# A change to a kernel

A Trainium2 kernel in Tile for eight cores. Each change is traced through the code before it is run; then its result is given, and at the end why.

## The inputs

From the reference program:

~~~python
kernel_name = 'mk_adaln_d1_jaxref_r8_7c14a1'
~~~

The reference program's inputs, by name, type and shape, before any split over the cores:

~~~text
L0_attn_x: bfloat16 [8, 512, 128]
L0_attn_A: bfloat16 [64, 64]
L0_attn_Bw: bfloat16 [64, 128]
L0_attn_Bb: bfloat16 [64]
L0_attn_Cw: bfloat16 [128, 64]
L0_attn_Cb: bfloat16 [128]
L0_attn_Dw: bfloat16 [128, 128]
L0_attn_Db: bfloat16 [128]
L0_attn_W_ih: bfloat16 [384, 128]
L0_attn_b_ih: bfloat16 [384]
L0_attn_W_hh: bfloat16 [384, 128]
L0_attn_b_hh: bfloat16 [384]
L0_attn_proj_w: bfloat16 [128, 128]
L0_attn_proj_b: bfloat16 [128]
L0_attn_gate_w: bfloat16 [2, 128]
L0_attn_gate_b: bfloat16 [2]
L0_ffn_gate_w: bfloat16 [8, 128]
L0_ffn_w1: bfloat16 [8, 128, 512]
L0_ffn_b1: bfloat16 [8, 512]
L0_ffn_w2: bfloat16 [8, 512, 128]
L0_ffn_b2: bfloat16 [8, 128]
L0_c: bfloat16 [8, 128]
L0_wmod: bfloat16 [128, 768]
~~~

## The kernel

This version passes the check below. Lines that stand in the diff are not repeated here, as marked.

~~~python
from contextlib import ExitStack
from concourse import mybir
import concourse.bass as bass
from concourse.masks import make_identity
F32 = mybir.dt.float32
BF = mybir.dt.bfloat16
F16 = mybir.dt.float16
I32 = mybir.dt.int32
# ... lines 9 to 25 stand in the diff
    nc = tc.nc
    out = outs[0]
    g = lambda n: ins["L0_attn_" + n]
    te, ve, se, gp, sy = nc.tensor, nc.vector, nc.scalar, nc.gpsimd, nc.sync
    with ExitStack() as ctx:
        cp = ctx.enter_context(tc.tile_pool(name="const", bufs=1))
        wk = ctx.enter_context(tc.tile_pool(name="work", bufs=2))
        pp = ctx.enter_context(tc.tile_pool(name="psum", bufs=1, space=bass.MemoryType.PSUM))
        def bank(tag, shape, dt=F32):
            return pp.tile(shape, dt, name=tag, tag=tag)
        def toks(i, off=0):
            lo = off + 256 * (i // 2) + i % 2
            return slice(lo, lo + 255, 2)
        def load(eng, name, shape, src):
            t = cp.tile(shape, BF, name=name)
# ... lines 41 to 62 stand in the diff
        sgw = load(sy, "sgw", [2, D], g("gate_w")[:, :])
        cbr = load(sy, "cbr", [1, D], g("Cb")[:].unsqueeze(0))
        dbr = load(sy, "dbr", [1, D], g("Db")[:].unsqueeze(0))
        pbr = load(sy, "pbr", [1, D], g("proj_b")[:].unsqueeze(0))
        gbr = load(sy, "gbr", [1, 2], g("gate_b")[:].unsqueeze(0))
        fgw = load(sy, "fgw", [8, D], ins["L0_ffn_gate_w"][:, :])
        b1r = load(sy, "b1r", [32, D], ins["L0_ffn_b1"][:, :].rearrange("e (c p) -> (e c) p", p=128))
# ... lines 70 to 75 stand in the diff
        gp.tensor_copy(idh[:], idb[:])
        atb = cp.tile([128, 128], BF, name="atb")
# ... lines 78 to 90 stand in the diff
        whhT = cp.tile([128, 3, D], BF, name="whhT")
        bwT = cp.tile([128, 64], BF, name="bwT")
        cwT = cp.tile([128, D], F16, name="cwT")
        dwT = cp.tile([128, D], F16, name="dwT")
        pwT = cp.tile([128, D], F16, name="pwT")
        gwT = cp.tile([128, 2], BF, name="gwT")
        fgT = cp.tile([128, 8], F32, name="fgT")
# ... lines 98 to 105 stand in the diff
        b2g = cp.tile([8, D], F16, name="b2g")
        S = cp.tile([128, 256], F16, name="S")
        Sw = cp.tile([128, NJ], F16, name="Sw")
        Shi = cp.tile([128, 256], BF, name="Shi")
# ... lines 110 to 316 stand in the diff
            te.matmul(pb[:], bwT[:], hT[:], start=True, stop=True)
            ve.tensor_scalar(bxf[:], pb[:], bcol[0:64, 4:5], None, ALU.add)
            atf = fb.tile([64, 64], F32, name="atf")
# ... lines 320 to 325 stand in the diff
            ve.memset(hr[:], 0.0)
            Sf = fb.tile([64, T], F32, name="Sf")
# ... lines 328 to 335 stand in the diff
                te.matmul(pu[:], atf[:], hs[:], start=True, stop=True)
                pg = bank("X0", [128, 4])
                for k in range(3):
                    te.matmul(pg[:, k:k + 1], wf[:, k, :], hr[:], start=True, stop=True)
                se.activation(hs[:], pu[:], AF.Silu, bias=bx1[:])
                ve.tensor_copy(Sf[:, at], hs[:])
                pre = fb.tile([128, 3], F32, name="pre")
                ve.tensor_tensor(pre[:, 0:1], pg[:, 0:1], cin[:, 1:2], ALU.add)
                ve.tensor_tensor(pre[:, 1:2], pg[:, 1:2], cin[:, 2:3], ALU.add)
                ve.tensor_tensor(pre[:, 2:3], pg[:, 2:3], cin[:, 0:1], ALU.add)
                tg = fb.tile([128, 2], F32, name="tg")
                se.activation(tg[:], pre[:, 0:2], AF.Tanh, scale=0.5)
                nv = fb.tile([128, 1], F32, name="nv")
                ve.scalar_tensor_tensor(nv[:], tg[:, 0:1], 1.0, pre[:, 2:3], ALU.add, ALU.mult)
                nt = fb.tile([128, 1], F32, name="nt")
                se.activation(nt[:], nv[:], AF.Tanh, bias=cin[:, 3:4])
                zz = fb.tile([128, 1], F32, name="zz")
                ve.tensor_scalar(zz[:], tg[:, 1:2], 0.5, 0.5, ALU.mult, ALU.add)
                df = fb.tile([128, 1], F32, name="df")
                ve.tensor_tensor(df[:], hr[:], nt[:], ALU.subtract)
                ve.scalar_tensor_tensor(hr[:], df[:], zz[:], nt[:], ALU.mult, ALU.add)
                ve.tensor_copy(GL[:, bass.ds(t + 1, 1)], hr[:])
            fhi = fb.tile([64, T], BF, name="fhi")
            ve.tensor_copy(fhi[:], Sf[:])
            flo = fb.tile([64, T], BF, name="flo")
            ve.tensor_tensor(flo[:], Sf[:], fhi[:], ALU.subtract)
            for o, i_ in ((Shi, fhi), (Slo, flo)):
                ve.tensor_copy(o[0:64, :], i_[:, 0:256])
                sy.dma_start(out=o[64:128, :], in_=i_[:, 256:512])
        x1 = cp.tile([128, 4, D], F32, name="x1")
        xn2 = cp.tile([128, 4, D], F32, name="xn2")
        h2f = cp.tile([128, T], F32, name="h2f")
        h2b = cp.tile([128, T], BF, name="h2b")
        selw = cp.tile([128, 4, 8], F32, name="selw")
        sel16 = cp.tile([128, 4, 8], F16, name="sel16")
# ... lines 371 to 379 stand in the diff
        s2 = cp.tile([128, 4, 6], F32, name="s2")
# ... lines 381 to 386 stand in the diff
            te.matmul(y1[i // 2][:, i % 2, :], hT[:, toks(i)], dwT[:], start=False, stop=False, skip_group_check=True)
            te.matmul(y1[i // 2][:, i % 2, :], Shi[rows, i % 2:256:2], cwT[rows, :], start=False, stop=False, skip_group_check=True)
            te.matmul(y1[i // 2][:, i % 2, :], Slo[rows, i % 2:256:2], cwT[rows, :], start=False, stop=True, skip_group_check=True)
        t1s = cp.tile([128, 4, D], F32, name="t1s")
        for i in range(4):
            ve.scalar_tensor_tensor(t1s[:, i, :], y1[i // 2][:, i % 2, :], gx[:, i, 0:1], x[:, i, :], ALU.mult, ALU.add)
        for i in range(4):
            te.matmul(y2[:, i, :], GL[:, toks(i, 1)], pwT[:], start=False, stop=True, skip_group_check=True)
        h2p = [bank("X0", [128, 256]), bank("X1", [128, 256])]
        for hf in range(2):
            for i in (2 * hf, 2 * hf + 1):
                ve.scalar_tensor_tensor(x1[:, i, :], y2[:, i, :], gx[:, i, 1:2], t1s[:, i, :], ALU.mult, ALU.add)
# ... lines 399 to 406 stand in the diff
            sl = slice(hf * 256, hf * 256 + 256)
            se.activation(h2b[:, sl], h2p[hf][:], AF.Identity, bias=modc[:, 3:4], scale=modc[:, 2:3])
            ve.tensor_scalar(h2f[:, sl], h2p[hf][:], modc[:, 2:3], modc[:, 3:4], ALU.mult, ALU.add)
        def gating(hf):
            hh = slice(2 * hf, 2 * hf + 2)
# ... lines 412 to 418 stand in the diff
            mx, sm, ew, em = (t1_(q) for q in ("mx", "sm", "ew", "em"))
            dl, ex, eq, oh = (t8(q) for q in ("dl", "ex", "eq", "oh"))
            ve.tensor_reduce(mx[:], lp[:], AX.X, ALU.max)
            ve.tensor_tensor(dl[:], lp[:], bc(mx), ALU.subtract)
            se.activation(ex[:], dl[:], AF.Exp)
            ve.scalar_tensor_tensor(eq[:], dl[:], 0.0, w8[:].unsqueeze(1).to_broadcast([128, 2, 8]), ALU.is_ge, ALU.mult)
            ve.tensor_reduce(em[:], eq[:], AX.X, ALU.max)
            ve.tensor_tensor(oh[:], eq[:], bc(em), ALU.is_equal)
            ve.tensor_reduce(sm[:], ex[:], AX.X, ALU.add)
# ... lines 428 to 439 stand in the diff
        nev = [0]
        def expert(hf, e):
            sl = slice(hf * 256, hf * 256 + 256)
            hid = wk.tile([128, 4, 256], BF, name="hid", bufs=3)
            for c in range(4):
                u = bank(("X0", "X1", "X2", "s0", "s1")[nev[0] % 5], [128, 256])
                te.matmul(u[:], w1[:, e, c * D:(c + 1) * D], h2b[:, sl], start=True, stop=True)
                col = b1T[:, 4 * e + c:4 * e + c + 1]
                if nev[0] % 3 == 2:
                    ve.tensor_scalar(hid[:, c, :], u[:], col, 0.0, ALU.add, ALU.max)
# ... lines 450 to 456 stand in the diff
                    te.matmul(o[:, q, :], hid[:, c, q * D:(q + 1) * D], w2g[:, 4 * e + c, :], start=c == 0, stop=c == 3)
                dst = mine if e == 7 else acc
                ve.scalar_tensor_tensor(dst[:, i, :], o[:, q, :], selw[:, i, e:e + 1], acc[:, i, :], ALU.mult, ALU.add)
        for hf in range(2):
            gating(hf)
            for e in range(8):
                expert(hf, e)
            with tc.collective(replica_groups=[list(range(8))], shared_outs=[every[hf][:]], sems=1) as cc:
                (recv,) = cc.sems
                cc.remote_dma_broadcast_einops(every[hf][:], mine[:, 2 * hf:2 * hf + 2, :].rearrange("p n d -> p (n d)"),
                                               remote_sem=recv, repeat="R p f -> S p R f")
                cc.wait_inc(recv, 16, acquire=[every[hf][:]])
            sy.dma_start(out=out[:, hf * 256:hf * 256 + 256, :].rearrange("r (p n) d -> p r (n d)", p=128),
                         in_=every[hf][:])
~~~

## The check

Each version is built for the chip and then run in the instruction-level simulator with its race detector on. The run must end, and the outputs must be finite and agree with the reference within bounds. A version can fail by a data race, a semaphore race, a deadlock, NaN or inf, wrong values, a read of memory that it has not written, or a refusal by the build. The simulator fills memory that was never written with NaN and refuses most reads of bytes that still belong to an earlier tile. Tile gives a tile its slot at its first write; tiles of one tag take their slots in the order in which the code first writes them, while other ready work may be reordered; a deadlock over slots is found when the kernel is built.

## Change 1, to the kernel above

~~~diff
--- before.py
+++ after.py
@@ -9,17 +9,16 @@
 AF = mybir.ActivationFunctionType
 ALU = mybir.AluOpType
 AX = mybir.AxisListType
+ET = mybir.EngineType
 CORES = ("core_a", "core_b", "hbm")
 T = 512
 D = 128
-SEG = [(0, 172), (172, 172), (344, 168)]
-NG = 14
+NG = 13
 WU = 64
 C = 8
 NJ = 32
-TOL_G = 2.0 ** -6
-TOL_S = 2.0 ** -5
-NOK = 640
+TOL_G = 2.0 ** -5
+TOL_S = 2.0 ** -4
 def input_shard_spec():
     return {"L0_attn_x": (CORES, None, None), "L0_c": (CORES, None)}
 def kernel(tc, ins, outs):
@@ -41,22 +40,22 @@
             dst = t[:].rearrange("p (a b) d -> p a (b d)", b=2) if name == "x" else t[:]
             eng.dma_start(out=dst, in_=src)
             return t
-        x = load(sy, "x", [128, 4, D], ins["L0_attn_x"][0].rearrange("(a p b) d -> p a b d", p=128, b=2).rearrange("p a b d -> p a (b d)"))
-        ccol = load(se, "ccol", [128, 1], ins["L0_c"][0].unsqueeze(1))
-        wmod = load(gp, "wmod", [128, 768], ins["L0_wmod"][:, :])
-        wih = load(sy, "wih", [128, 3, D], g("W_ih")[:, :].rearrange("(c p) d -> p c d", p=128))
-        bih = load(se, "bih", [1, 384], g("b_ih")[:].unsqueeze(0))
-        whh = load(sy, "whh", [128, 3, D], g("W_hh")[:, :].rearrange("(c p) d -> p c d", p=128))
-        bhh = load(se, "bhh", [1, 384], g("b_hh")[:].unsqueeze(0))
         eps = cp.tile([128, 1], F32, name="eps")
         ve.memset(eps[:], 1e-5)
         tiny = cp.tile([128, 1], F32, name="tiny")
-        se.activation(tiny[:], eps[:], AF.Sqrt)
+        se.activation(tiny[:], eps[:], AF.Ln)
+        x = load(sy, "x", [128, 4, D], ins["L0_attn_x"][0].rearrange("(a p b) d -> p a b d", p=128, b=2).rearrange("p a b d -> p a (b d)"))
+        wmod = load(gp, "wmod", [128, 768], ins["L0_wmod"][:, :])
+        wih = load(se, "wih", [128, 3, D], g("W_ih")[:, :].rearrange("(c p) d -> p c d", p=128))
+        ccol = load(sy, "ccol", [128, 1], ins["L0_c"][0].unsqueeze(1))
+        whh = load(se, "whh", [128, 3, D], g("W_hh")[:, :].rearrange("(c p) d -> p c d", p=128))
+        bih = load(sy, "bih", [1, 384], g("b_ih")[:].unsqueeze(0))
+        bhh = load(sy, "bhh", [1, 384], g("b_hh")[:].unsqueeze(0))
+        sBw = load(sy, "sBw", [64, D], g("Bw")[:, :])
+        sA = load(sy, "sA", [64, 2, 64], g("A")[:, :].unsqueeze(1).to_broadcast([64, 2, 64]))
+        bbr = load(sy, "bbr", [1, 2, 64], g("Bb")[:].unsqueeze(0).unsqueeze(0).to_broadcast([1, 2, 64]))
         idb = cp.tile([128, 128], BF, name="idb")
         make_identity(nc, idb[:])
-        sA = load(sy, "sA", [64, 2, 64], g("A")[:, :].unsqueeze(1).to_broadcast([64, 2, 64]))
-        sBw = load(sy, "sBw", [64, D], g("Bw")[:, :])
-        bbr = load(sy, "bbr", [1, 2, 64], g("Bb")[:].unsqueeze(0).unsqueeze(0).to_broadcast([1, 2, 64]))
         sDw = load(sy, "sDw", [128, D], g("Dw")[:, :])
         sPw = load(sy, "sPw", [128, D], g("proj_w")[:, :])
         sCw = load(sy, "sCw", [128, 2, 64], g("Cw")[:, :].unsqueeze(1).to_broadcast([128, 2, 64]))
@@ -70,6 +69,8 @@
         b2r = load(sy, "b2r", [8, D], ins["L0_ffn_b2"][:, :])
         w2 = load(sy, "w2", [128, 32, D], ins["L0_ffn_w2"][:, :, :].rearrange("e (c p) h -> p (e c) h", p=128))
         w1 = load(sy, "w1", [128, 8, 512], ins["L0_ffn_w1"][:, :, :].rearrange("e h f -> h e f"))
+        order = tc.manual_schedule(engines={ET.PE, ET.Activation, ET.DVE, ET.Pool})
+        order.__enter__()
         ones = cp.tile([1, D], BF, name="ones")
         gp.memset(ones[:], 1.0)
         idh = cp.tile([128, 128], F16, name="idh")
@@ -78,13 +79,12 @@
         gp.memset(atb[:], 0.0)
         bxp = cp.tile([128, WU + 256], F16, name="bxp")
         gp.memset(bxp[0:64, 0:WU], 0.0)
-        G = [cp.tile([128, T + 1], F16, name=f"G{i}") for i in range(3)]
+        G = [cp.tile([128, T + 1], F16, name=f"G{i}") for i in range(2)]
         for t_ in G:
             gp.memset(t_[:, 0:1], 0.0)
-        GL = G[2]
-        IR = cp.tile([128, 2, T], F16, name="IR")
-        IZ = cp.tile([128, 2, T], F16, name="IZ")
-        zer = cp.tile([128, T], F16, name="zer")
+        GL = G[(NG - 1) % 2]
+        INJ = cp.tile([128, 4, 4, 128], F16, name="INJ")
+        zer = cp.tile([128, 4, 128], F16, name="zer")
         gp.memset(zer[:], 0.0)
         hT = cp.tile([128, T], F16, name="hT")
         wihT = cp.tile([128, 3, D], BF, name="wihT")
@@ -98,8 +98,8 @@
         b1T = cp.tile([128, 32], F32, name="b1T")
         modc = cp.tile([128, 4], F32, name="modc")
         bcol = cp.tile([128, 5], F32, name="bcol")
-        gaB = cp.tile([128, D], F32, name="gaB")
-        gbB = cp.tile([128, D], F32, name="gbB")
+        gab = cp.tile([128, 2, D], F32, name="gab")
+        gaB, gbB = gab[:, 0, :], gab[:, 1, :]
         gx = cp.tile([128, 4, 2], F32, name="gx")
         ybr = cp.tile([1, 2, D], F16, name="ybr")
         w2g = cp.tile([128, 32, D], BF, name="w2g")
@@ -110,207 +110,283 @@
         Slo = cp.tile([128, 256], BF, name="Slo")
         st = cp.tile([128, 4, 6], F32, name="st")
         mv = cp.tile([128, 4, 2], F32, name="mv")
+        sd = cp.tile([128, 4], F32, name="sd")
+        rs = cp.tile([128, 4], F32, name="rs")
+        xn = cp.tile([128, 4, D], F16, name="xn")
+        csb = cp.tile([128, 128], F16, name="csb")
+        cc_ = cp.tile([128, 3], F32, name="cc_")
         for i in range(4):
             ve.bn_stats(st[:, i, :], x[:, i, :])
+        ve.tensor_scalar(cc_[:, 0:1], ccol[:], -80.0, None, ALU.max)
+        for i in range(4):
             ve.bn_aggr(mv[:, i, :], st[:, i, :])
-        sd = cp.tile([128, 4], F32, name="sd")
-        se.activation(sd[:], mv[:, :, 1], AF.Sqrt, bias=eps[:])
-        rs = cp.tile([128, 4], F32, name="rs")
-        ve.reciprocal(rs[:], sd[:])
-        csb = cp.tile([128, 128], F16, name="csb")
-        se.activation(csb[:], ccol[:].to_broadcast([128, 128]), AF.Silu)
-        xn = cp.tile([128, 4, D], F16, name="xn")
-        for i in range(4):
-            ve.tensor_scalar(xn[:, i, :], x[:, i, :], mv[:, i, 0:1], rs[:, i:i + 1], ALU.subtract, ALU.mult)
+        se.activation(cc_[:, 1:2], cc_[:, 0:1], AF.Exp, scale=-1.0)
+        se.activation(sd[:], mv[:, :, 1], AF.Ln, bias=eps[:])
+        se.activation(rs[:], sd[:], AF.Exp, scale=-0.5)
+        ve.tensor_scalar(cc_[:, 1:2], cc_[:, 1:2], 1.0, None, ALU.add)
+        ve.reciprocal(cc_[:, 2:3], cc_[:, 1:2])
+        ve.tensor_scalar(csb[:], ccol[:].to_broadcast([128, 128]), cc_[:, 2:3], None, ALU.mult)
+        se.activation(tiny[:], eps[:], AF.Silu)
         mcp = bank("X0", [128, 16])
-        wtp = bank("X1", [128, 3, D], BF)
-        for k in range(3):
-            te.transpose(wtp[:, k, :], wih[:, k, :], idb[:])
-        ve.tensor_copy(wihT[:], wtp[:])
-        for k, j in enumerate((1, 0, 4, 3)):
-            te.matmul(mcp[:, k:k + 1], wmod[:, j * D:(j + 1) * D], csb[:, 0:1], start=True, stop=True)
+        wtp = bank("ZA", [128, 3, D], BF)
+        xtp = bank("ZB", [128, T], F16)
         for k in range(3):
             te.matmul(mcp[:, 4 + k:5 + k], bih[:, k * D:(k + 1) * D], ones[:, 0:1], start=True, stop=k == 2)
             if k < 2:
                 te.matmul(mcp[:, 4 + k:5 + k], bhh[:, k * D:(k + 1) * D], ones[:, 0:1], start=False, stop=True)
         te.matmul(mcp[:, 7:8], bhh[:, 256:384], ones[:, 0:1], start=True, stop=True)
+        for k in range(3):
+            te.transpose(wtp[:, k, :], wih[:, k, :], idb[:])
+        for k, j in enumerate((1, 0, 4, 3)):
+            te.matmul(mcp[:, k:k + 1], wmod[:, j * D:(j + 1) * D], csb[:, 0:1], start=True, stop=True)
         te.matmul(mcp[:, 8:9], bbr[:].rearrange("o a b -> o (a b)"), ones[:, 0:1], start=True, stop=True)
+        for i in range(4):
+            ve.tensor_scalar(xn[:, i, :], x[:, i, :], mv[:, i, 0:1], rs[:, i:i + 1], ALU.subtract, ALU.mult)
+            te.transpose(xtp[:, i * D:(i + 1) * D], xn[:, i, :], idh[:])
+        se.copy(wihT[:], wtp[:])
         ve.tensor_copy(modc[:], mcp[:, 0:4])
-        ve.tensor_scalar(modc[:, 0:4:2], mcp[:, 0:4:2], 1.0, None, ALU.add)
         ve.tensor_copy(bcol[:], mcp[:, 4:9])
-        ve.tensor_scalar(bcol[:, 3:4], mcp[:, 7:8], 0.5, None, ALU.mult)
-        xtp = bank("X2", [128, T], F16)
-        for i in range(4):
-            te.transpose(xtp[:, i * D:(i + 1) * D], xn[:, i, :], idh[:])
+        ve.tensor_scalar(modc[:, 0:4:2], modc[:, 0:4:2], 1.0, None, ALU.add)
+        ve.tensor_scalar(bcol[:, 3:4], bcol[:, 3:4], 0.5, None, ALU.mult)
         ile = lambda ap: ap.rearrange("d (q p) -> d p q", q=2)
         two = lambda ap: ap.rearrange("d (p q) -> d p q", q=2)
         ve.tensor_scalar(two(hT[:, 0:256]), ile(xtp[:, 0:256]), modc[:, 0:1], modc[:, 1:2], ALU.mult, ALU.add)
         se.activation(two(hT[:, 256:512]), ile(xtp[:, 256:512]), AF.Identity, bias=modc[:, 1:2], scale=modc[:, 0:1])
-        gp.tensor_scalar(IR[:, 0, :], zer[:], bcol[:, 3:4], None, ALU.add)
-        for k, tag, dst in ((0, "Z0", IR[:, 1, :]), (2, "Z1", IZ[:, 1, :]), (1, "Z2", IZ[:, 0, :])):
-            ip = bank(tag, [128, T])
-            te.matmul(ip[:], wihT[:, k, :], hT[:], start=True, stop=True)
-            if k == 2:
-                ve.tensor_scalar(dst, ip[:], bcol[:, k:k + 1], None, ALU.add)
-            else:
-                se.activation(dst, ip[:], AF.Identity, bias=bcol[:, k:k + 1])
-        wtq = bank("X1", [128, 3, D], BF)
-        for k in range(3):
-            te.transpose(wtq[:, k, :], whh[:, k, :], idb[:])
-        ve.tensor_copy(whhT[:, 0:2, :], wtq[:, 0:2, :])
-        ve.tensor_scalar(whhT[:, 2, :], wtq[:, 2, :], 0.5, None, ALU.mult)
+        ve.tensor_scalar(INJ[:, :, 0, :], zer[:], bcol[:, 3:4], None, ALU.add)
         stp = bank("s1", [128, 128], BF)
         te.transpose(stp[:, 0:64], sA[:].rearrange("m a k -> m (a k)"), idb[0:64, 0:64])
         te.transpose(stp[:, 64:128], sBw[:], idb[0:64, 0:64])
+        for h in range(2):
+            hs_ = slice(256 * h, 256 * h + 256)
+            for k, tag in ((0, "X1"), (1, "X2"), (2, "X3")):
+                ip = bank(tag, [128, 256])
+                te.matmul(ip[:], wihT[:, k, :], hT[:, hs_], start=True, stop=True)
+                dst = INJ[:, 2 * h:2 * h + 2, k + 1, :]
+                src = ip[:].rearrange("p (s t) -> p s t", s=2)
+                if k == 1:
+                    ve.tensor_scalar(dst, src, bcol[:, k:k + 1], None, ALU.add)
+                else:
+                    se.activation(dst, src, AF.Identity, bias=bcol[:, k:k + 1])
+            if h == 0:
+                ve.tensor_copy(bwT[:], stp[:, 64:128])
+                bp = bank("s0", [128, WU + 256])
+                te.matmul(bp[0:64, 0:256], bwT[:], hT[:, 0:256], start=True, stop=True)
+            else:
+                te.matmul(bp[64:128, :], bwT[:], hT[:, 256 - WU:512], start=True, stop=True)
         ve.tensor_copy(atb[0:64, 0:64], stp[0:64, 0:64])
         ve.tensor_copy(atb[64:128, 64:128], stp[64:128, 0:64])
-        ve.tensor_copy(bwT[:], stp[:, 64:128])
-        bp = bank("s0", [128, WU + 256])
-        te.matmul(bp[0:64, 0:256], bwT[:], hT[:, 0:256], start=True, stop=True)
-        te.matmul(bp[64:128, :], bwT[:], hT[:, 256 - WU:512], start=True, stop=True)
+        se.activation(bxp[0:64, WU:], bp[0:64, 0:256], AF.Identity, bias=bcol[0:64, 4:5])
         ve.tensor_scalar(bxp[64:128, :], bp[64:128, :], bcol[64:128, 4:5], None, ALU.add)
-        se.activation(bxp[0:64, WU:], bp[0:64, 0:256], AF.Identity, bias=bcol[0:64, 4:5])
+        wtq = bank("ZA", [128, 3, D], BF)
+        for k in range(3):
+            te.transpose(wtq[:, k, :], whh[:, k, :], idb[:])
+        se.copy(whhT[:, 0:2, :], wtq[:, 0:2, :])
+        se.mul(whhT[:, 2, :], wtq[:, 2, :], 0.5)
         state = [None]
         step_no = [-WU]
-        def ssm_step():
+        live = {}
+        def ssm_pe():
             s = step_no[0]
-            step_no[0] += 1
+            if s >= C:
+                return
             p = bank(f"s{s % 2}", [128, NJ])
             i0 = WU + s
             te.matmul(p[:], idh[:], bxp[:, i0:i0 + 8 * (NJ - 1) + 1:8], start=True, stop=state[0] is None)
             if state[0] is not None:
                 te.matmul(p[:], atb[:], state[0], start=False, stop=True)
+            live["p"] = p
+        def ssm_act():
+            s = step_no[0]
+            if s >= C:
+                return
+            step_no[0] += 1
             if s >= 0:
                 o = S[:, s:s + 8 * (NJ - 1) + 1:8]
             elif s == -1:
                 o = Sw[:]
             else:
                 o = wk.tile([128, NJ], F16, name="ss")[:]
-            se.activation(o, p[:], AF.Silu)
+            se.activation(o, live["p"][:], AF.Silu)
             state[0] = o
-        def buf(k):
-            return GL if k == NG - 1 else G[k % 2]
-        def gru_seg(k, j):
-            lo, n = SEG[j]
-            sl = slice(lo, lo + n)
-            dst = buf(k)
-            X = bank(f"X{j}", [128, 2, 172])
-            Z = bank(f"Z{j}", [128, 2, 172])
-            w = lambda nm: wk.tile([128, 172], F16, name=f"{nm}{j}")[:, 0:n]
-            tr, tz, z, zc, pm, nn, b = (w(q) for q in ("tr", "tz", "z", "zc", "pm", "nn", "b"))
-            if k:
-                hp = buf(k - 1)[:, sl]
-                te.matmul(X[:, :, 0:n], idh[:], IR[:, :, sl], start=True, stop=False, skip_group_check=True)
-                te.matmul(Z[:, :, 0:n], idh[:], IZ[:, :, sl], start=True, stop=False, skip_group_check=True)
-                te.matmul(X[:, 0, 0:n], whhT[:, 2, :], hp, start=False, stop=False, skip_group_check=True)
-                te.matmul(X[:, 1, 0:n], whhT[:, 0, :], hp, start=False, stop=True, skip_group_check=True)
-                te.matmul(Z[:, 0, 0:n], whhT[:, 1, :], hp, start=False, stop=False, skip_group_check=True)
-                rin, hn, zin = X[:, 1, 0:n], X[:, 0, 0:n], Z[:, 0, 0:n]
-            else:
-                te.matmul(Z[:, 1, 0:n], idh[:], IZ[:, 1, sl], start=True, stop=False, skip_group_check=True)
-                rin, hn, zin = IR[:, 1, sl], IR[:, 0, sl], IZ[:, 0, sl]
-            se.activation(tr, rin, AF.Tanh, scale=0.5)
-            ve.scalar_tensor_tensor(pm, tr, 1.0, hn, ALU.add, ALU.mult)
-            se.activation(tz, zin, AF.Tanh, scale=0.5)
-            te.matmul(Z[:, 1, 0:n], idh[:], pm, start=False, stop=True, skip_group_check=True)
-            gp.tensor_scalar(zc, tz, -0.5, 0.5, ALU.mult, ALU.add)
-            gp.tensor_scalar(z, tz, 0.5, 0.5, ALU.mult, ALU.add)
-            se.activation(nn, Z[:, 1, 0:n], AF.Tanh)
-            ve.tensor_tensor(b, zc, nn, ALU.mult)
-            init = 0.0 if j == 0 else dst[:, lo:lo + 1]
-            ve.tensor_tensor_scan(dst[:, lo + 1:lo + n + 1], z, b, init, ALU.mult, ALU.add)
-        total, done = WU + C, 0
-        for k in range(NG):
-            for j in range(3):
-                gru_seg(k, j)
-                while done < min(total, 2 * (3 * k + j + 1)):
-                    ssm_step()
-                    done += 1
-            if k == NG - 2:
-                okt = cp.tile([128, NOK], BF, name="okt")
-                gp.memset(okt[:, T + NJ:], 1.0)
-                a, b = buf(k), buf(k - 1)
-                dg = cp.tile([128, T], BF, name="dg")
-                for lo, n in SEG:
-                    sl, s1 = slice(lo, lo + n), slice(lo + 1, lo + n + 1)
-                    gp.tensor_tensor(dg[:, sl], a[:, s1], b[:, s1], ALU.subtract)
-                    gp.tensor_tensor(dg[:, sl], dg[:, sl], dg[:, sl], ALU.mult)
-                    gp.tensor_scalar(okt[:, sl], dg[:, sl], TOL_G * TOL_G, None, ALU.is_le)
-            if k == 4:
-                nw = cp.tile([128, 192], F16, name="nw")
-                gp.memset(nw[:], 0.0)
-                gp.tensor_scalar(nw[:, 64:192], idh[:], -1.0, None, ALU.mult)
-                idf = cp.tile([128, 128], F32, name="idf")
-                gp.tensor_copy(idf[:], idb[:])
-                w8 = cp.tile([128, 8], F32, name="w8")
-                for e in range(8):
-                    gp.memset(w8[:, e:e + 1], float(8 - e))
-                onef = cp.tile([128, 1], F32, name="onef")
-                gp.memset(onef[:], 1.0)
-                oneb = cp.tile([128, 1], BF, name="oneb")
-                gp.memset(oneb[:], 1.0)
-            if 3 <= k < 11:
-                e = k - 3
-                gp.tensor_tensor(w2g[:, 4 * e:4 * e + 4, :], w2[:, 4 * e:4 * e + 4, :],
-                                 gbB[:].unsqueeze(1).to_broadcast([128, 4, D]), ALU.mult)
-            if k == 0:
-                mbp = bank("X0", [128, 256])
-                te.matmul(mbp[:, 0:128], csb[:], wmod[:, 256:384], start=True, stop=True)
-                te.matmul(mbp[:, 128:256], csb[:], wmod[:, 640:768], start=True, stop=True)
-                for o, sl in ((gaB, slice(0, 128)), (gbB, slice(128, 256))):
-                    ab = wk.tile([128, D], F32, name="ab")
-                    ve.tensor_scalar(ab[:], mbp[:, sl], -1.0, 0.25, ALU.mult, ALU.max)
-                    ve.tensor_tensor(ab[:], mbp[:, sl], ab[:], ALU.max)
-                    sg = wk.tile([128, D], F32, name="sg")
-                    ve.tensor_scalar(sg[:], mbp[:, sl], 0.0, 2.0, ALU.is_ge, ALU.mult)
-                    ve.scalar_tensor_tensor(o[:], sg[:], -1.0, ab[:], ALU.add, ALU.mult)
-                t2 = bank("X1", [128, 512], BF)
-                te.transpose(t2[:, 0:128], sCw[:].rearrange("f a s -> f (a s)"), idb[:])
-                te.transpose(t2[:, 128:256], sDw[:], idb[:])
-                te.transpose(t2[:, 256:384], sPw[:], idb[:])
-                te.transpose(t2[:, 384:386], sgw[:], idb[0:2, 0:2])
-                te.transpose(t2[:, 386:394], fgw[:], idb[0:8, 0:8])
-                te.transpose(t2[:, 394:426], b1r[:], idb[0:32, 0:32])
-                ve.tensor_tensor(cwT[:], t2[:, 0:128], gaB[:], ALU.mult)
-                ve.tensor_tensor(dwT[:], t2[:, 128:256], gaB[:], ALU.mult)
-                ve.tensor_tensor(pwT[:], t2[:, 256:384], gaB[:], ALU.mult)
-                ve.tensor_copy(gwT[:], t2[:, 384:386])
-                ve.tensor_copy(fgT[:], t2[:, 386:394])
-                ve.tensor_copy(b1T[:], t2[:, 394:426])
-                cd = wk.tile([1, D], F32, name="cd")
-                gp.tensor_tensor(cd[:], cbr[:], dbr[:], ALU.add)
-                gp.tensor_tensor(ybr[:, 0, :], cd[:], gaB[0:1, :], ALU.mult)
-                gp.tensor_tensor(ybr[:, 1, :], pbr[:], gaB[0:1, :], ALU.mult)
-                gp.tensor_tensor(b2g[:], b2r[:], gbB[0:8, :], ALU.mult)
-                gpp = bank("X2", [128, 4, 2])
-                for i in range(4):
-                    te.matmul(gpp[:, i, :], hT[:, toks(i)], gwT[:], start=True, stop=False)
-                    te.matmul(gpp[:, i, :], ones[:], gbr[:], start=False, stop=True)
-                gt = wk.tile([128, 4, 2], F32, name="gt")
-                se.activation(gt[:], gpp[:], AF.Tanh, scale=0.5)
-                ve.tensor_scalar(gx[:], gt[:], 0.5, 0.5, ALU.mult, ALU.add)
-            if done == total and step_no[0] == C:
+        X = [bank(f"X{j}", [128, 2, 128]) for j in range(4)]
+        Z = [bank(z_, [128, 4, 128]) for z_ in ("ZA", "ZB")]
+        U = {}
+        NU = 4 * NG
+        def unit(u):
+            if u not in U:
+                k, j = u // 4, u % 4
+                U[u] = {q: wk.tile([128, 128], F16, name=f"{q}{j}")[:] for q in ("tr", "tz", "z", "zc", "pm", "nn", "b")}
+            return U[u]
+        def zr(u, q):
+            return Z[u % 2][:, 2 * ((u % 4) // 2) + q, :]
+        def pe_inj(u):
+            if 4 <= u < NU:
+                te.matmul(X[u % 4][:], idh[:], INJ[:, u % 4, 0:2, :], start=True, stop=False, skip_group_check=True)
+        def pe_w(u):
+            if 4 <= u < NU:
+                k, j = u // 4, u % 4
+                hp = G[(k - 1) % 2][:, 128 * j:128 * j + 128]
+                te.matmul(X[j][:, 1, :], whhT[:, 0, :], hp, start=False, stop=False, skip_group_check=True)
+                te.matmul(X[j][:, 0, :], whhT[:, 2, :], hp, start=False, stop=True, skip_group_check=True)
+                te.matmul(zr(u, 0), idh[:], INJ[:, j, 2, :], start=True, stop=False, skip_group_check=True)
+                te.matmul(zr(u, 0), whhT[:, 1, :], hp, start=False, stop=True, skip_group_check=True)
+        def act_rz(u):
+            if u < NU:
+                j, t_ = u % 4, unit(u)
+                se.activation(t_["tr"], X[j][:, 1, :] if u >= 4 else INJ[:, j, 1, :], AF.Tanh, scale=0.5)
+                se.activation(t_["tz"], zr(u, 0) if u >= 4 else INJ[:, j, 2, :], AF.Tanh, scale=0.5)
+        def pool_z(u):
+            if u < NU:
+                t_ = unit(u)
+                gp.tensor_scalar(t_["zc"], t_["tz"], -0.5, 0.5, ALU.mult, ALU.add)
+                gp.tensor_scalar(t_["z"], t_["tz"], 0.5, 0.5, ALU.mult, ALU.add)
+        def dve_pm(u):
+            if u < NU:
+                j, t_ = u % 4, unit(u)
+                ve.scalar_tensor_tensor(t_["pm"], t_["tr"], 1.0, X[j][:, 0, :] if u >= 4 else INJ[:, j, 0, :], ALU.add, ALU.mult)
+        def pe_pm(u):
+            if u < NU:
+                te.matmul(zr(u, 1), idh[:], INJ[:, u % 4, 3, :], start=True, stop=False, skip_group_check=True)
+                te.matmul(zr(u, 1), idh[:], unit(u)["pm"], start=False, stop=True, skip_group_check=True)
+        def act_n(u):
+            if u < NU:
+                se.activation(unit(u)["nn"], zr(u, 1), AF.Tanh)
+        def dve_b(u):
+            if 0 <= u:
+                t_ = unit(u)
+                ve.tensor_tensor(t_["b"], t_["zc"], t_["nn"], ALU.mult)
+        def dve_scan(u):
+            if 0 <= u:
+                k, j = u // 4, u % 4
+                dst, t_, lo = G[k % 2], unit(u), 128 * j
+                ve.tensor_tensor_scan(dst[:, lo + 1:lo + 129], t_["z"], t_["b"], 0.0 if j == 0 else dst[:, lo:lo + 1], ALU.mult, ALU.add)
+        extra = {}
+        def later(n, f):
+            extra.setdefault(n, []).append(f)
+        mb = cp.tile([128, 256], F32, name="mb")
+        ab = cp.tile([128, 256], F32, name="ab")
+        tw = cp.tile([128, 426], BF, name="tw")
+        nw = cp.tile([128, 192], F16, name="nw")
+        idf = cp.tile([128, 128], F32, name="idf")
+        w8 = cp.tile([128, 8], F32, name="w8")
+        oneb = cp.tile([128, 1], BF, name="oneb")
+        nid = nw[:, 64:192]
+        def prep_a():
+            p = bank("s0", [128, 256])
+            te.matmul(p[:, 0:128], csb[:], wmod[:, 256:384], start=True, stop=True)
+            te.matmul(p[:, 128:256], csb[:], wmod[:, 640:768], start=True, stop=True)
+            se.copy(mb[:], p[:])
+        def prep_b():
+            p = bank("s1", [128, 512], BF)
+            te.transpose(p[:, 0:128], sCw[:].rearrange("f a s -> f (a s)"), idb[:])
+            te.transpose(p[:, 128:256], sDw[:], idb[:])
+            te.transpose(p[:, 256:384], sPw[:], idb[:])
+            te.transpose(p[:, 384:386], sgw[:], idb[0:2, 0:2])
+            te.transpose(p[:, 386:394], fgw[:], idb[0:8, 0:8])
+            te.transpose(p[:, 394:426], b1r[:], idb[0:32, 0:32])
+            se.copy(tw[:], p[:, 0:426])
+        def prep_c():
+            p = bank("s0", [128, 4, 2])
+            for i in range(4):
+                te.matmul(p[:, i, :], hT[:, toks(i)], gwT[:], start=True, stop=False)
+                te.matmul(p[:, i, :], ones[:], gbr[:], start=False, stop=True)
+            live["gt"] = wk.tile([128, 4, 2], F32, name="gt")
+            se.activation(live["gt"][:], p[:], AF.Tanh, scale=0.5)
+        pool_jobs = [
+            lambda: gp.tensor_scalar(ab[:], mb[:], -1.0, 0.25, ALU.mult, ALU.max),
+            lambda: gp.tensor_tensor(ab[:], mb[:], ab[:], ALU.max),
+            lambda: gp.tensor_scalar(mb[:], mb[:], 0.0, 2.0, ALU.is_ge, ALU.mult),
+            lambda: gp.tensor_scalar(mb[:], mb[:], -1.0, None, ALU.add),
+            lambda: gp.tensor_tensor(gab[:].rearrange("p a d -> p (a d)"), mb[:], ab[:], ALU.mult),
+            lambda: gp.tensor_copy(gwT[:], tw[:, 384:386]),
+            lambda: gp.tensor_tensor(cwT[:], tw[:, 0:128], gaB, ALU.mult),
+            lambda: gp.tensor_tensor(dwT[:], tw[:, 128:256], gaB, ALU.mult),
+            lambda: gp.tensor_tensor(pwT[:], tw[:, 256:384], gaB, ALU.mult),
+            lambda: gp.tensor_copy(fgT[:], tw[:, 386:394]),
+            lambda: gp.tensor_copy(b1T[:], tw[:, 394:426]),
+            lambda: gp.tensor_tensor(cd[:], cbr[:], dbr[:], ALU.add),
+            lambda: gp.tensor_tensor(ybr[:, 0, :], cd[:], gab[0:1, 0, :], ALU.mult),
+            lambda: gp.tensor_tensor(ybr[:, 1, :], pbr[:], gab[0:1, 0, :], ALU.mult),
+            lambda: gp.tensor_tensor(b2g[:], b2r[:], gab[0:8, 1, :], ALU.mult),
+            lambda: gp.memset(nw[:], 0.0),
+            lambda: gp.tensor_scalar(nid, idh[:], -1.0, None, ALU.mult),
+            lambda: gp.tensor_copy(idf[:], idb[:]),
+            lambda: [gp.memset(w8[:, e:e + 1], float(8 - e)) for e in range(8)],
+            lambda: gp.memset(oneb[:], 1.0),
+            lambda: gp.tensor_scalar(gx[:], live["gt"][:], 0.5, 0.5, ALU.mult, ALU.add),
+        ]
+        cd = cp.tile([1, D], F32, name="cd")
+        later(5, prep_a)
+        later(9, prep_b)
+        for q, f in enumerate(pool_jobs):
+            later(12 + 1 * q, f)
+        later(22, prep_c)
+        def split_s():
+            gp.tensor_copy(Shi[:], S[:])
+            gp.tensor_tensor(Slo[:], S[:], Shi[:], ALU.subtract)
+        okt = cp.tile([128, 3], F32, name="okt")
+        okb = cp.tile([128, 3], BF, name="okb")
+        junk = cp.tile([128, 256], F16, name="junk")
+        def seams():
+            dsp = bank("s1", [128, NJ])
+            te.matmul(dsp[:], idh[:], Sw[:], start=True, stop=False, skip_group_check=True)
+            te.matmul(dsp[:, 1:NJ], nid, S[:, 7:8 * (NJ - 1):8], start=False, stop=False, skip_group_check=True)
+            te.matmul(dsp[:, 0:1], nw[:, 0:128], S[:, 255:256], start=False, stop=True, skip_group_check=True)
+            se.activation(junk[:, 0:NJ], dsp[:], AF.Square, scale=1.0 / TOL_S, accum_out=okt[:, 2:3])
+        def change(h):
+            a_, b_ = G[(NG - 2) % 2], G[(NG - 1) % 2]
+            p = live.setdefault("chg", None) or bank("s0", [128, T])
+            live["chg"] = p
+            sl = slice(1 + 256 * h, 257 + 256 * h)
+            te.matmul(p[:, 256 * h:256 * h + 256], idh[:], a_[:, sl], start=True, stop=False, skip_group_check=True)
+            te.matmul(p[:, 256 * h:256 * h + 256], nid, b_[:, sl], start=False, stop=True, skip_group_check=True)
+        def measure():
+            for h in range(2):
+                se.activation(junk[:], live["chg"][:, 256 * h:256 * h + 256], AF.Square, scale=1.0 / TOL_G, accum_out=okt[:, h:h + 1])
+            gp.tensor_scalar(okb[:], okt[:], 1.0, None, ALU.is_le)
+        act_rz(0)
+        pool_z(0)
+        act_rz(1)
+        pool_z(1)
+        act_rz(2)
+        pool_z(2)
+        for n in range(-2, NU):
+            dve_b(n)
+            dve_pm(n + 2)
+            pe_pm(n + 2)
+            ssm_pe()
+            if n + 3 >= 3:
+                act_rz(n + 3)
+                pool_z(n + 3)
+            act_n(n + 2)
+            ssm_act()
+            dve_scan(n)
+            pe_w(n + 4)
+            pe_inj(n + 6)
+            for f in extra.get(n, []):
+                f()
+            if n % 2 == 1:
+                ssm_pe()
+                ssm_act()
+            if n == 4 * (NG - 2) + 1:
+                pass
+            if step_no[0] == C:
                 step_no[0] += 1
-                gp.tensor_copy(Shi[:], S[:])
-                gp.tensor_tensor(Slo[:], S[:], Shi[:], ALU.subtract)
-                dsp = bank("s1", [128, NJ])
-                te.matmul(dsp[:], idh[:], Sw[:], start=True, stop=False, skip_group_check=True)
-                te.matmul(dsp[:, 1:NJ], nw[:, 64:192], S[:, 7:8 * (NJ - 1):8], start=False, stop=False, skip_group_check=True)
-                te.matmul(dsp[:, 0:1], nw[:, 0:128], S[:, 255:256], start=False, stop=True, skip_group_check=True)
-                dsq = cp.tile([128, NJ], BF, name="dsq")
-                se.activation(dsq[:], dsp[:], AF.Square)
-        gp.tensor_scalar(okt[:, T:T + NJ], dsq[:], TOL_S * TOL_S, None, ALU.is_le)
-        cnt = bank("s1", [128, 1])
-        for q in range(NOK // 128):
-            te.matmul(cnt[:], okt[:, q * 128:(q + 1) * 128], oneb[:], start=q == 0, stop=q == NOK // 128 - 1)
-        cnts = cp.tile([128, 1], F32, name="cnts")
-        se.copy(cnts[:], cnt[:])
+                split_s()
+                seams()
+            if n == 4 * (NG - 1) - 1:
+                change(0)
+                change(1)
+                measure()
+        assert step_no[0] > C
+        order.__exit__(None, None, None)
         tot = bank("s1", [1, 1])
-        te.matmul(tot[:], cnts[:], onef[:], start=True, stop=True)
+        for q in range(3):
+            te.matmul(tot[:], okb[:, q:q + 1], oneb[:], start=q == 0, stop=q == 2)
         flag = cp.tile([1, 1], I32, name="flag")
         se.copy(flag[:], tot[:])
-        fr = nc.values_load(flag[0:1, 0:1], min_val=0, max_val=128 * NOK)
-        with tc.If(fr < 128 * NOK):
+        fr = nc.values_load(flag[0:1, 0:1], min_val=0, max_val=384)
+        with tc.If(fr < 384):
             fb = cp
             bxf = fb.tile([64, T], F32, name="bxf")
             pb = bank("s0", [64, T])
@@ -320,6 +396,9 @@
             ve.tensor_copy(atf[:], atb[0:64, 0:64])
             wf = fb.tile([128, 3, D], F32, name="wf")
             ve.tensor_copy(wf[:], whhT[:])
+            IC = fb.tile([128, 4, T], F16, name="IC")
+            for q in range(4):
+                ve.tensor_copy(IC[:, q, :].rearrange("p (s t) -> p s t", s=4), INJ[:, :, q, :])
             hs = fb.tile([64, 1], F32, name="hs")
             ve.memset(hs[:], 0.0)
             hr = fb.tile([128, 1], F32, name="hr")
@@ -328,8 +407,7 @@
             with tc.For_i(0, T) as t:
                 at = bass.ds(t, 1)
                 cin = fb.tile([128, 4], F32, name="cin")
-                ve.tensor_copy(cin[:, 0:2], IR[:, :, at].rearrange("p a o -> p (a o)"))
-                ve.tensor_copy(cin[:, 2:4], IZ[:, :, at].rearrange("p a o -> p (a o)"))
+                ve.tensor_copy(cin[:], IC[:, :, at].rearrange("p a o -> p (a o)"))
                 bx1 = fb.tile([64, 1], F32, name="bx1")
                 ve.tensor_copy(bx1[:], bxf[:, at])
                 pu = bank("s1", [64, 1])
@@ -371,9 +449,9 @@
         acc = cp.tile([128, 4, D], F32, name="acc")
         mine = cp.tile([128, 4, D], BF, name="mine")
         every = [cp.tile([128, 8, 256], BF, name=f"every{q}") for q in range(2)]
-        se.activation(tiny[:], eps[:], AF.Sqrt)
-        y1 = [bank("Z0", [128, 2, D]), bank("Z2", [128, 2, D])]
-        y2 = bank("Z1", [128, 4, D])
+        se.activation(tiny[:], eps[:], AF.Ln)
+        y1 = [bank("ZA", [128, 2, D]), bank("X3", [128, 2, D])]
+        y2 = bank("ZB", [128, 4, D])
         for q in range(2):
             te.matmul(y1[q][:], ones[:], ybr[:, 0:1, :].to_broadcast([1, 2, D]), start=True, stop=False, skip_group_check=True)
         te.matmul(y2[:], ones[:], ybr[:, 1:2, :].to_broadcast([1, 4, D]), start=True, stop=False, skip_group_check=True)
@@ -381,6 +459,9 @@
         m2 = cp.tile([128, 4, 2], F32, name="m2")
         d2 = cp.tile([128, 4], F32, name="d2")
         r2 = cp.tile([128, 4], F32, name="r2")
+        for e in range(8):
+            gp.tensor_tensor(w2g[:, 4 * e:4 * e + 4, :], w2[:, 4 * e:4 * e + 4, :],
+                             gbB.unsqueeze(1).to_broadcast([128, 4, D]), ALU.mult)
         for i in range(4):
             hf = i // 2
             rows = slice(64 * hf, 64 * hf + 64)
@@ -399,8 +480,8 @@
                 ve.bn_stats(s2[:, i, :], x1[:, i, :])
                 ve.bn_aggr(m2[:, i, :], s2[:, i, :])
             hh = slice(2 * hf, 2 * hf + 2)
-            se.activation(d2[:, hh], m2[:, hh, 1], AF.Sqrt, bias=eps[:])
-            ve.reciprocal(r2[:, hh], d2[:, hh])
+            se.activation(d2[:, hh], m2[:, hh, 1], AF.Ln, bias=eps[:])
+            se.activation(r2[:, hh], d2[:, hh], AF.Exp, scale=-0.5)
             for q, i in enumerate((2 * hf, 2 * hf + 1)):
                 ve.tensor_scalar(xn2[:, i, :], x1[:, i, :], m2[:, i, 0:1], r2[:, i:i + 1], ALU.subtract, ALU.mult)
                 te.transpose(h2p[hf][:, q * D:(q + 1) * D], xn2[:, i, :], idf[:])
@@ -412,7 +493,7 @@
             t8 = lambda nm: cp.tile([128, 2, 8], F32, name=f"{nm}{hf}")
             t1_ = lambda nm: cp.tile([128, 2], F32, name=f"{nm}{hf}")
             bc = lambda v: v[:].unsqueeze(2).to_broadcast([128, 2, 8])
-            lp = bank("Z2", [128, 2, 8])
+            lp = bank("X3", [128, 2, 8])
             for q in range(2):
                 i = 2 * hf + q
                 te.matmul(lp[:, q, :], h2f[:, i * D:(i + 1) * D], fgT[:], start=True, stop=True)
@@ -428,12 +509,12 @@
             ve.reciprocal(ew[:], sm[:])
             ve.tensor_tensor(selw[:, hh, :], oh[:], bc(ew), ALU.mult)
             gp.tensor_copy(sel16[:, hh, :], selw[:, hh, :])
-            swp = bank("Z2", [8, 256], F16)
+            swp = bank("X3", [8, 256], F16)
             for q in range(2):
                 te.transpose(swp[:, q * D:(q + 1) * D], sel16[:, 2 * hf + q, :], idh[:])
             swT = cp.tile([8, 256], F16, name=f"swT{hf}")
             ve.tensor_copy(swT[:], swp[:])
-            b2p = bank("Z2", [128, 2, D])
+            b2p = bank("X3", [128, 2, D])
             for q in range(2):
                 te.matmul(b2p[:, q, :], swT[:, q * D:(q + 1) * D], b2g[:], start=True, stop=True)
             ve.tensor_tensor(acc[:, hh, :], b2p[:], x1[:, hh, :], ALU.add)
@@ -450,7 +531,7 @@
                 else:
                     se.activation(hid[:, c, :], u[:], AF.Relu, bias=col)
                 nev[0] += 1
-            o = bank(("Z0", "Z1")[e % 2], [128, 2, D])
+            o = bank(("ZA", "ZB")[e % 2], [128, 2, D])
             for q in range(2):
                 i = 2 * hf + q
                 for c in range(4):
~~~

### Trace

1. Hunks in order.
 - Constants: `NG = 13`, looser tolerances; `SEG` and `NOK` go; `ET` is new.
 - Loads: reordered between the sy and se queues; `tiny` now uses Ln.
 - `order = tc.manual_schedule(engines={ET.PE, ET.Activation, ET.DVE, ET.Pool})` opens.
 - Tiles: two `G`, so `GL = G[0]`; `INJ` replaces `IR`/`IZ`; `gab` holds `gaB`/`gbB`.
 - Prologue: rsqrt as Exp(-0.5 Ln), silu by Exp and reciprocal; banks X0, X1 to X3, ZA, ZB, s0, s1.
 - GRU: 52 pipelined units of 128 columns, with SSM steps, prep jobs and seam tests between.
 - Flag: 384 instead of 128*640.
 - Fallback: reads `IC`.
 - Tail: Z0, Z2, Z1 become ZA, X3, ZB; `w2g` is computed after the If.

2. PSUM space. The tags are X0, X1, X2, X3, ZA, ZB, s0 and s1, which is eight tiles of at most 2 KiB. The Trainium skill's PSUM page gives eight 2 KiB banks per partition, so they fit exactly. `Z` as [128,4,128] F32 is 2048 B, `change`'s [128,T] F32 is 2048 B, and `bp` is 1280 B. No printed tail line still names Z0, Z1 or Z2.

3. Do the prologue banks turn over in program order? ZA holds `wtp` (read by `se.copy(wihT...)`), then `wtq` (read by the `whhT` writes), then `Z[0]`. ZB holds `xtp`, then `Z[1]`. X1 to X3 each hold `ip` for h=0, `ip` for h=1, then `X[j]`. X0 holds `mcp`, then `X[0]`. s0 holds `bp`, then step -64's `p`; s1 holds `stp`, then step -63's. Every reader stands before the next tile's first write, so a fixed engine order has no slot cycle here.

4. Prologue operands. In `mcp`, columns 4 and 5 each take bih with start and then bhh directly after, so no other start clears their bits between. Columns 0 to 3, 6, 7 and 8 are single matmuls. `csb` comes from `cc_[:,2:3]`; exp of at most 80 stays finite in F32, and the reciprocal is finite. `rs` = exp(-0.5 ln(var+1e-5)) is the same rsqrt. `zer` [128,4,128] matches `INJ[:, :, 0, :]`. `INJ` q=0..3 is hn bias, r, z, n, the old order of IR0, IR1, IZ0, IZ1.

5. Unit dependencies, first trips. Before the loop `act_rz` and `pool_z` run for units 0, 1 and 2. At n=-2: `dve_pm(0)`, `pe_pm(0)`, `act_n(0)`, `pe_inj(4)`. At n=-1: unit 1, and `pe_inj(5)`. At n=0: `dve_b(0)` has `zc` and `nn`; `dve_pm(2)`; `act_rz(3)`; `dve_scan(0)` writes G[0][1:129]; `pe_w(4)` reads G[0][0:128], where column 0 is the memset. At n=1 `dve_pm(3)` has `tr` from n=0. At n=2 `dve_pm(4)` reads X[0], complete since `pe_w(4)`. No value is read before its writer.

6. A middle trip, n=20: `dve_pm(22)` uses X[2], filled by `pe_inj(22)` at n=16 and `pe_w(22)` at n=18. `act_rz(23)` uses `pe_w(23)` from n=19. `pe_inj(26)` then overwrites X[2], after both of its readers, tr at n=19 and pm at n=20. The last trip n=51 does `dve_b(51)` and `dve_scan(51)`; the others stop at `u < NU`.

7. Can two groups in one Z bank destroy each other? The Trainium skill's PSUM page says a start clears the bits of the whole bank, not data. Units u and u+2 share `Z[u%2]`. `pe_w` issues `zr(u,0)` start and accumulate adjacent; `pe_pm` does so for `zr(u,1)`. PE is in the ordered set, and the Trainium skill's TensorE page keeps matmuls in program order. Each group is therefore finished before another start; data persists. X[j] is open from `pe_inj` to `pe_w`, but nothing else uses that bank meanwhile. This suspicion is answered by the adjacency of the pairs.

8. Is G with two buffers enough? Scan k overwrites iterate k-2 in columns 128j+1 to 128j+128. Their readers, `pe_w` of iteration k-1 for j and j+1, were emitted at trips n-4 and n-3. `change` at n=47 follows `dve_scan(47)`, so G[1] holds all of iterate 11 and G[0] still iterate 10; scan(48) follows. `GL` = G[0] ends with iterate 12.

9. The s banks and SSM count. One step runs per trip, plus one on odd n; after odd n there are 1.5(n+3) steps, so 72 are done at n=45. Then `split_s` and `seams` run, `step_no` becomes 9, and the assert holds. `prep_a` (n=5, s0), `prep_b` (n=9, s1) and `prep_c` (n=22, s0) each follow the `ssm_act` that read the last `p`. The `ss` tile of step s is read at s+1, before the slot's reuse at s+2. Unit tiles with two slots: u+8 is first written at n=u+5, after scan(u).

10. Prep writers. mb (n=5) is used from n=12, `gab` is written at 16, `gwT` at 17 and read at 22; `gt` at 22 is read at 32; `nw` and `nid` at 27 and 28 are read at 45; `oneb` at 31. `cd` is bound before the lambdas run. GpSimd touches only SBUF in these jobs, never PSUM.

11. Flag. Three accumulator columns give `okt`, each written by a Square whose sum goes to F32; `okb` is 0/1; three [128,1] by [128,1] matmuls sum to 384 at most. If a row's norm is too large the If runs. The second `change` call finds `live["chg"]` already set. Its start clears bits after group 0 is complete, so both halves keep their data.

12. Fallback and tail. `IC` [128,4,512] is filled from `INJ` inside the If; `cin` order matches step 4, and `GL` is rewritten whole. `w2g` needs `gab` and `w2`, both ready; experts read it afterwards. y1[1] in X3 is read before `lp` takes X3. `idf`, `w8`, `b1T`, `fgT` and `b2g` all have writers at n ≤ 30. Removed `onef`, `cnts` and `dsq` have no printed use left. SBUF growth is a few KiB.

13. Weighing. No certain fault was met. The riskiest new access is the accumulate into a shared Z bank, closed by the adjacent start and accumulate lines in `pe_w` and `pe_pm` under the fixed PE order. What remains is the behaviour of `manual_schedule` and numeric closeness with one fewer iteration, which `change` and `measure` guard with the fallback. The forecast is a pass.

Verdict before the run: it passes the check (chance of passing: 77 in 100).

### Result

The version was refused by the build.

~~~text
AssertionError: tensor_tensor on nc.gpsimd: max with in0 dt.float32, in1 dt.float32 and out dt.float32 has no Pool-engine datapath: with a floating-point out the Pool engine runs only pow, or add, subtract and mult on floating-point inputs (neuron-cc: NCC_IBIR766 "the Pool engine only supports pow/add/subtract/mult for float TensorTensor", or NCC_IXCG966 / NCC_IXCG083 when in0 is a 32- or 64-bit integer); use nc.vector.tensor_tensor
~~~

## Why change 1 failed

Another version passed the same check. Against the failing version:

~~~diff
--- before.py
+++ after.py
@@ -294,7 +294,7 @@
             se.activation(live["gt"][:], p[:], AF.Tanh, scale=0.5)
         pool_jobs = [
             lambda: gp.tensor_scalar(ab[:], mb[:], -1.0, 0.25, ALU.mult, ALU.max),
-            lambda: gp.tensor_tensor(ab[:], mb[:], ab[:], ALU.max),
+            lambda: ve.tensor_tensor(ab[:], mb[:], ab[:], ALU.max),
             lambda: gp.tensor_scalar(mb[:], mb[:], 0.0, 2.0, ALU.is_ge, ALU.mult),
             lambda: gp.tensor_scalar(mb[:], mb[:], -1.0, None, ALU.add),
             lambda: gp.tensor_tensor(gab[:].rearrange("p a d -> p (a d)"), mb[:], ab[:], ALU.mult),
@@ -319,8 +319,8 @@
         later(5, prep_a)
         later(9, prep_b)
         for q, f in enumerate(pool_jobs):
-            later(12 + 1 * q, f)
-        later(22, prep_c)
+            later(12 + q + (q > 0) + (q > 1), f)
+        later(24, prep_c)
         def split_s():
             gp.tensor_copy(Shi[:], S[:])
             gp.tensor_tensor(Slo[:], S[:], Shi[:], ALU.subtract)
~~~

The build refuses the second entry of `pool_jobs`: `lambda: gp.tensor_tensor(ab[:], mb[:], ab[:], ALU.max)`. `mb` and `ab` are both allocated as F32 [128, 256], so this is a two-tensor max with floating-point inputs and output on the Pool engine. The rule that decides the case comes from the message: with a floating-point output, Pool's tensor_tensor runs only pow, or add, subtract and mult on floating-point inputs. The first version had this step as `ve.tensor_tensor(ab[:], mbp[:, sl], ab[:], ALU.max)`, on the Vector engine, reading the PSUM tile `mbp`; the change moved it to `gp` together with its neighbours. Those neighbours include a tensor_scalar with `ALU.max`, a tensor_scalar with `ALU.is_ge`, and two-tensor mults, and the passing version keeps them on Pool.

The repair's first hunk, `ve.tensor_tensor(ab[:], mb[:], ab[:], ALU.max)`, cures the fault: the same arithmetic runs on an engine that has it. The second hunk only re-spaces the jobs and moves `prep_c` from trip 22 to 24; the `gwT` copy moves from 17 to 19, still ahead of its reader. It has no part in the refusal.

On a chip. The build refuses this version, so no program exists and nothing reaches a chip.

The trace in hindsight. Step 10 went wrong. It covers `pool_jobs` with "GpSimd touches only SBUF in these jobs, never PSUM" and checks when each buffer is written, but not whether Pool has each job's operation. Memory legality was taken for operand legality. The printed diff showed the danger: the removed line ran this max as `ve.tensor_tensor(ab[:], mbp[:, sl], ab[:], ALU.max)`, and it was the only two-tensor max handed to `gp`; every Pool tensor_tensor in the old version was a subtract, mult or add. No skill page lists Pool's float operations, so the message supplies the rule.

One smaller slip is not decisive: step 8 puts the `pe_w` readers of the columns that the scan of trip n overwrites at trips n-4 and n-3. `pe_w(n + 4)` runs four trips ahead of its unit, so those readers, units n-4 and n-3, were emitted at trips n-8 and n-7, and the conclusion that two buffers are enough still holds. Step 9's count is right: 48 trips from -2 to 45 plus 24 odd ones give 72. Step 13's "No certain fault was met" and its forecast of a pass are false because of the gap in step 10.

To carry over. When a change moves elementwise work from the Vector engine to GpSimd, check each instruction's operation and dtypes as well as its memory: by this message a floating-point two-tensor `ALU.max` is refused there, while add, subtract, mult and pow are accepted.
